# A change to a kernel

A Trainium2 kernel in raw Bass. Each change is traced through the code before it is run; then its result is given, and at the end why.

## The inputs

From the reference program:

~~~python
kernel_name = 'mk_pixart_seq_d4_seqx_r4_32abc5'
~~~

The reference program's inputs, by name, type and shape:

~~~text
x: float32 [16, 256, 256]
cond_1024: float32 [16, 256]
ctx_1024: float32 [16, 77, 256]
mask_BxS2_bf1: bool [16, 77]
mask_SxS_bk0: bool [256, 256]
L0_xcond_adaLN_W: float32 [256, 2304]
L0_xcond_adaLN_b: float32 [2304]
L0_xcond_norm1_w: float32 [256]
L0_xcond_qkv_W: float32 [256, 768]
L0_xcond_attn_out_W: float32 [256, 256]
L0_xcond_normc_w: float32 [256]
L0_xcond_cq_W: float32 [256, 256]
L0_xcond_ck_W: float32 [256, 256]
L0_xcond_cv_W: float32 [256, 256]
L0_xcond_co_W: float32 [256, 256]
L0_xcond_norm2_w: float32 [256]
L0_xcond_mlp_W1: float32 [256, 1024]
L0_xcond_mlp_b1: float32 [1024]
L0_xcond_mlp_W2: float32 [1024, 256]
L0_xcond_mlp_b2: float32 [256]
L1_xcond_Wq: float32 [256, 256]
L1_xcond_bq: float32 [256]
L1_xcond_Wkv: float32 [256, 512]
L1_xcond_bkv: float32 [512]
L1_xcond_Wp: float32 [256, 256]
L1_xcond_bp: float32 [256]
L1_xcond_Wss_q: float32 [256, 512]
L1_xcond_bss_q: float32 [512]
L1_xcond_Wss_kv: float32 [256, 512]
L1_xcond_bss_kv: float32 [512]
L2_xcond_W_mod: float32 [256, 1536]
L2_xcond_b_mod: float32 [1536]
L2_xcond_W_qkv: float32 [256, 768]
L2_xcond_b_qkv: float32 [768]
L2_xcond_W_proj: float32 [256, 256]
L2_xcond_b_proj: float32 [256]
L2_xcond_W_qc: float32 [256, 256]
L2_xcond_b_qc: float32 [256]
L2_xcond_W_kvc: float32 [256, 512]
L2_xcond_b_kvc: float32 [512]
L2_xcond_W_cproj: float32 [256, 256]
L2_xcond_b_cproj: float32 [256]
L2_xcond_W_mlp1: float32 [256, 1024]
L2_xcond_b_mlp1: float32 [1024]
L2_xcond_W_mlp2: float32 [1024, 256]
L2_xcond_b_mlp2: float32 [256]
L3_xcond_ln1_w: float32 [512, 256]
L3_xcond_ln1_b: float32 [512]
L3_xcond_ln2_w: float32 [512, 256]
L3_xcond_ln2_b: float32 [512]
L3_xcond_ln3_w: float32 [512, 256]
L3_xcond_ln3_b: float32 [512]
L3_xcond_qkv_w: float32 [768, 256]
L3_xcond_sa_out_w: float32 [256, 256]
L3_xcond_q_w: float32 [256, 256]
L3_xcond_k_w: float32 [256, 256]
L3_xcond_v_w: float32 [256, 256]
L3_xcond_ca_out_w: float32 [256, 256]
L3_xcond_ffn_w1: float32 [1024, 256]
L3_xcond_ffn_b1: float32 [1024]
L3_xcond_ffn_w2: float32 [256, 1024]
L3_xcond_ffn_b2: float32 [256]
~~~

## The kernel

This version passes the check below. Parts that the changes do not touch are left out, as marked.

~~~python
from contextlib import ExitStack
import concourse.bass as bass
from concourse import mybir
F32 = mybir.dt.float32
F32R = mybir.dt.float32r
BF16 = mybir.dt.bfloat16
U8 = mybir.dt.uint8
ALU = mybir.AluOpType
ACT = mybir.ActivationFunctionType
AX_X = mybir.AxisListType.X
P = 128
B, S, D = 16, 256, 256
H, HD = 16, 16
CTX = 77
CTXP = CTX + 1
FF = 4 * D
TC = S // P
FC = D // P
FFC = FF // P
PAIRS = H // 2
SCALE = HD ** -0.5
MASKED = 2.0 ** 120
VW = 32
VC = HD + 1
HG = P // VW
NG = H // HG
HALVES = 2
PER_HALF = NG // HALVES
SLOTS = 6
# ... lines 30 to 35 left out
QUERIES = 4
# ... lines 37 to 75 stand in the diff
HOP = {"pe": 0.29, "act": 0.21, "dve": 0.14, "pool": 0.12, "sp": 0.1}
TABLE = 1.28
ISSUE = {"ldw": 2.5, "zq": 0.63, "lh": 1.26, "ll": 0.63, "sd": 0.63}
TILES = {"S": "rows", "ST": "rows", "W": "columns"}
# ... lines 80 to 82 left out
    whole, mask, context = blk.whole, 1 if blk.mask else 0, not blk.whole and j == 1
# ... lines 84 to 114 left out
    def __init__(self, job, k, blk, name, j, eng, after, fill):
        self.job, self.li, self.seq, self.slot = job, job // B, job % B, job % SLOTS
        self.k, self.blk, self.name, self.j, self.eng, self.fill = k, blk, name, j, eng, fill
        self.after = [a for a in after if a is not None]
        self.before, self.cost = [], cost(blk, name, j)
        self.takes, self.gives = rings_of(blk, name, j)
        self.buf = self.n = None
        self.prior, self.got, self.times = {}, {}, {}
def rings_of(blk, name, j):
    takes, gives = (), ()
# ... lines 125 to 152 left out
    if name == "ldx":
        takes += ("x_in",)
# ... lines 155 to 160 stand in the diff
    if name == "W" and j == NG - 1:
        gives += ("own",) if blk.whole else ("cross",)
    if name == "pv":
        takes, gives = takes + ("back",), gives + ("gen",)
# ... lines 165 to 173 left out
class Program:
    def __init__(self):
        self.step, self.steps, self.ends, self.weights = {}, [], {}, {}
        for job in range(len(LAYERS) * B):
            self.job_steps(job)
        for st in self.steps:
            for a in st.after:
                a.before.append(st)
        for st in reversed(self.steps):
            st.rank = st.cost + HOP[st.eng] + max([b.rank for b in st.before if b.job == st.job], default=0.0)
        self.run()
    def add(self, job, k, blk, name, j, eng, after, fill=None):
        st = Step(job, k, blk, name, j, eng, after, fill)
        self.step[job, k, name, j] = st
# ... lines 188 to 208 stand in the diff
            ln = add("ln", 0, "dve", [last, left])
            nx = add("nx", 0, "dve", [add("rs", 0, "pool", [ln])])
            xT = add("xT", 0, "pe", [nx])
            xe = add("xe", 0, "act", [xT], xT)
            xb = add("xb", 0, "pool", [nx, ready, gate, None if k else kept]) if blk.out_bias else None
# ... lines 214 to 226 stand in the diff
            up = add("up", j, "pe", [xe, ready])
            ups.append(add("ge", j, "act", [up], up))
        for c in range(TC):
# ... lines 230 to 242 stand in the diff
            qkv = add("qkv", 1, "pe", [xe, ready, qkv])
            keys = high_and_low(1, qkv)
# ... lines 245 to 260 stand in the diff
        for u in range(blk.uses):
            rows = add("S", u, "pe", queries + keys)
# ... lines 263 to 280 left out
        for h in range(HALVES if blk.whole else 1):
            atT = add("atT", h, "pe", divided[h:h + 1] if blk.whole else divided)
            joined.append(add("ae", h, "act", [atT], atT))
        out = add("out", 0, "pe", joined)
# ... lines 285 to 295 stand in the diff
        table, now, events, left = None, 0.0, [], len(self.steps)
        for st in self.steps:
# ... lines 298 to 312 left out
            was, self.tiles = self.tiles, TILES.get(st.name, "whole")
# ... lines 314 to 324 left out
        while left:
            started = False
            for eng in ENGINES:
                if busy[eng] > now + 1e-9:
                    continue
# ... lines 330 to 336 stand in the diff
                if st.name in loads:
# ... lines 338 to 389 left out
# ... lines 390 to 400 stand in the diff
def column(n):
    return n % (PAIRS // FC) * FC + n // (PAIRS // FC)
def dit_stack(nc, a):
    plan = Program()
    step = plan.step
    keep = ExitStack()
    with keep:
        def sb(name, shape, dt=F32, stack=keep):
            return stack.enter_context(nc.sbuf_tensor(name, shape, dt))
        def sem(name):
            return keep.enter_context(nc.semaphore(name))
        def per_slot(name, shape, dt=F32):
            return [sb(f"{name}{s}", shape, dt) for s in range(SLOTS)]
# ... lines 414 to 416 left out
        gen = [keep.enter_context(nc.psum_tensor(f"gen{b}", [P, 512], F32)) for b in range(GEN)]
# ... lines 418 to 422 left out
        b_qk = sb("b_qk", [P, 6, FC])
        mod_all = sb("mod_all", [P, B, N_MOD * 2 * FC])
        maskq = sb("maskq", [P, 2, TC * S], BF16)
        maskk = sb("maskk", [P, 2, TC * S], BF16)
# ... lines 427 to 429 left out
        x_dram = nc.dram_tensor("x_scratch", (B, S, D), F32, kind="Internal").ap()
        parts_dram = nc.dram_tensor("parts_scratch", (SLOTS, 3, P, 2, FC * S), F32, kind="Internal").ap()
# ... lines 432 to 453 left out
        adaln_loaded = {key: sem(f"adaln_loaded_{key}") for key in ("L0", "L1q", "L1kv", "L2", "L3a", "L3b", "L3c")}
# ... lines 455 to 467 left out
        with ExitStack() as pro:
# ... lines 469 to 471 left out
            ada = {"L0": sb("ada0", [P, FC, 9 * D], F32, pro), "L1q": sb("ada1q", [P, FC, 2 * D], F32, pro),
                   "L1kv": sb("ada1kv", [P, FC, 2 * D], F32, pro), "L2": sb("ada2", [P, FC, 6 * D], F32, pro),
                   "L3a": sb("ada3a", [P, FC, 2 * D], F32, pro), "L3b": sb("ada3b", [P, FC, 2 * D], F32, pro),
                   "L3c": sb("ada3c", [P, FC, 2 * D], F32, pro)}
# ... lines 476 to 479 left out
            gates = sb("gates", [B, N_GATE * D], F32, pro)
# ... lines 481 to 507 left out
            with nc.Block() as block:
# ... lines 509 to 591 left out
                def _(pe):
# ... lines 593 to 611 left out
                    for g, (key, col, silu) in enumerate(gate_src):
                        c = siluT if silu else condT
                        out = banks[g // 2][0:B, g % 2 * D:g % 2 * D + D]
                        for kc in range(FC):
                            pe.matmul(out, c[:, kc, :], ada[key][:, kc, col:col + D], start=kc == 0, stop=False)
# ... lines 617 to 626 stand in the diff
        gate = [sb(f"gate{i}", [P, D]) for i in range(GATES)]
        xhat = per_slot("xhat", [P, TC, D])
# ... lines 629 to 639 stand in the diff
        rstd = per_slot("rstd", [P, TC])
        c_stats = per_slot("c_stats", [CTX, 6])
        c_mean_var = per_slot("c_mean_var", [CTX, 2])
        c_var_eps = per_slot("c_var_eps", [CTX, 1])
# ... lines 644 to 647 left out
# ... lines 648 to 670 stand in the diff
        x_stored = slot_sems("x_stored")
        var_ready, rstd_ready, xhat_ready = (sem(n) for n in ("var_ready", "rstd_ready", "xhat_ready"))
        c_var_ready, c_rstd_ready, chat_ready = (sem(n) for n in ("c_var_ready", "c_rstd_ready", "chat_ready"))
        max_turned, hi_done, lo_done = (sem(n) for n in ("max_turned", "hi_done", "lo_done"))
        high_stored, low_stored, parts_placed = ([slot_sems(f"{n}{way}_") for way in range(3)]
                                                 for n in ("high_stored", "low_stored", "parts_placed"))
# ... lines 677 to 680 left out
        gen_full = [sem(f"gen_full{b}") for b in range(GEN)]
        gen_moved = [sem(f"gen_moved{b}") for b in range(GEN)]
        score_full = [sem(f"score_full{b}") for b in range(SCORES)]
        max_done = [sem(f"max_done{b}") for b in range(SCORES)]
# ... lines 685 to 707 stand in the diff
            return gen_full[fill.buf], fill.nf + 1
        def moved(fill):
            return gen_moved[fill.buf], fill.n + 1
        def score_filled(fill):
            return score_full[fill.buf], fill.nf + 1
# ... lines 713 to 719 stand in the diff
        def stored(job):
# ... lines 721 to 730 left out
        def queries_of(st):
# ... lines 732 to 737 stand in the diff
            return rows_ready[st.j][st.slot], 16 * st.nth_part
        def width(st):
            return FC * CTXP if way(st) == 2 else FC * S
        def wait_parts(eng, st):
            eng.wait_ge(*stored_high(of(st, "ph", st.j)))
            eng.wait_ge(*stored_low(of(st, "pw", st.j)))
        def way(st):
            return st.j if st.blk.whole or st.j == 0 else 2
# ... lines 746 to 751 left out
        def stored_low(pw):
# ... lines 753 to 760 stand in the diff
            return key_columns(t) if way(st) == 2 else t[:, :].rearrange("p (c k) -> p c k", c=FC)
        with nc.Block() as block:
            @block.sync
            def _(sp):
                def load_x(st):
# ... lines 766 to 771 left out
                    if st.li:
                        sp.wait_ge(*stored(st.job - B))
                    src = x_dram if st.li else a["x"]
                    sp.dma_start(x_in[buf][:, :, :], src[st.seq].rearrange("(c p) d -> p c d", p=P)).then_inc(x_loaded[buf], 16)
                def load_context(st):
# ... lines 777 to 785 stand in the diff
                    sp.dma_start(gate[buf][:, :], src).then_inc(gate_loaded[buf], 16)
# ... lines 787 to 792 stand in the diff
# ... lines 793 to 822 left out
                def store_x(st):
                    s = st.slot
                    sp.wait_ge(*moved(ends_in(st.job)))
                    dst = a["out"] if st.li == len(LAYERS) - 1 else x_dram
                    sp.dma_start(dst[st.seq].rearrange("(c p) d -> p c d", p=P), x[s][:, :, :]).then_inc(x_stored[s], 16)
                def load_weights(st):
# ... lines 829 to 836 stand in the diff
                    elif st.name == "ldc":
# ... lines 838 to 854 left out
                for s in range(SLOTS):
                    sp.wait_ge(x_stored[s], 16 * len(range(s, len(LAYERS) * B, SLOTS)))
            @block.tensor
            def _(pe):
# ... lines 859 to 867 stand in the diff
# ... lines 868 to 876 left out
                def project(out, xT, weight, cols):
                    for fc in range(FC):
                        mm = pe.matmul(out, xT[:, fc], weight[:, fc, cols], start=fc == 0, stop=fc == FC - 1)
                    return mm
# ... lines 881 to 898 left out
                def project_in(st):
                    s, blk, j = st.slot, st.blk, st.j
                    context = not blk.whole and j > 0
                    pe.wait_ge(*moved(of(st, "cT" if context else "xT")))
# ... lines 903 to 919 stand in the diff
                        for t in range(2):
                            rows, first = slice(64 * t, 64 * t + 64), 64 - 64 * half
# ... lines 922 to 1000 left out
                def transpose_output(st):
# ... lines 1002 to 1009 left out
                    mm.then_inc(gen_full[st.buf], 1)
                def project_out(st):
                    s, blk = st.slot, st.blk
                    for h in range(HALVES if blk.whole else 1):
# ... lines 1014 to 1020 stand in the diff
                    pe.wait_ge(*moved(of(st, "xT")))
                    wait_weights(st)
                    buf = fill(st)
# ... lines 1024 to 1030 stand in the diff
                    for j in range(FFC // 2):
# ... lines 1032 to 1038 stand in the diff
                        transpose_tokens(st)
# ... lines 1040 to 1060 left out
            def _(act):
# ... lines 1062 to 1070 left out
                        act.wait_ge(weighed, before.nth_all)
# ... lines 1072 to 1081 stand in the diff
                for st in plan.order["act"]:
                    s, blk, j = st.slot, st.blk, st.j
                    if st.name == "xe":
# ... lines 1085 to 1090 left out
                        ins.then_inc(gen_moved[st.fill.buf], 1)
                    elif st.name == "ce":
# ... lines 1093 to 1101 stand in the diff
                        if blk.whole:
# ... lines 1103 to 1140 left out
                    elif st.name == "ae":
                        act.wait_ge(*filled(st.fill))
                        chunks = chunks_of(blk, j)
# ... lines 1144 to 1152 stand in the diff
                        fn = ACT.Gelu_apprx_tanh if blk.gelu == "tanh" else ACT.Gelu
# ... lines 1154 to 1157 left out
            def _(pool):
                n_gated, read = 0, None
                for st in plan.order["pool"]:
# ... lines 1161 to 1164 left out
                    elif st.name == "crs":
                        pool.wait_ge(c_var_ready, of(st, "cl").nth_all)
                        pool.tensor_tensor(c_rstd[s][:, :], c_var_eps[s][:, :], minus_half[0:CTX, 0:1], ALU.pow).then_inc(c_rstd_ready, 1)
                    elif st.name == "xb":
# ... lines 1169 to 1176 stand in the diff
                                pool.wait_ge(biased, read.nth_all)
                            n_gated, read = n_gated + 1, st
                            pool.tensor_tensor(gated_bias[:, :], add[:, :], gate[gate_of(st)][:, :], ALU.mult).then_inc(gated, 1)
# ... lines 1180 to 1183 left out
            def _(dve):
# ... lines 1185 to 1189 left out
                def statistics(st):
# ... lines 1191 to 1198 left out
                    dve.memset(pause[:, :], 0.0)
# ... lines 1200 to 1206 stand in the diff
                    for c in range(TC):
                        ins = dve.tensor_scalar(xhat[s][:, c, :], src[:, c, :], mean_var[s][:, c, 0:1], rstd[s][:, c:c + 1],
                                                ALU.subtract, ALU.mult)
                    ins.then_inc(xhat_ready, 1)
                def context_statistics(st):
                    s, ctx = st.slot, of(st, "ldc")
                    dve.wait_ge(*loaded_context(ctx))
# ... lines 1214 to 1220 stand in the diff
                    dve.tensor_scalar(ctx[:, :], ctx[:, :], c_mean_var[s][:, 0:1], c_rstd[s][:, 0:1],
                                      ALU.subtract, ALU.mult).then_inc(chat_ready, 1)
                def turn(st):
# ... lines 1224 to 1236 left out
                    link(dve.tensor_tensor(other, other, table(st, sinT), ALU.mult))
# ... lines 1238 to 1248 stand in the diff
                    dve.wait_ge(hi_done, of(st, "hi", j).nth_all)
# ... lines 1250 to 1259 left out
                    else:
# ... lines 1261 to 1273 stand in the diff
                            dve.wait_ge(weighed, before.nth_all)
                        dve.tensor_tensor(v_cross[cross_of(st)][:, :, 0:HD], src, vb, ALU.add).then_inc(gen_moved[st.fill.buf], 1)
                        return
# ... lines 1277 to 1283 stand in the diff
                    ins.then_inc(gen_moved[st.fill.buf], 1)
# ... lines 1285 to 1369 left out
    def get(name):
        return np.ascontiguousarray(inputs[name])
# ... lines 1372 to 1389 left out
    mask = np.asarray(inputs["mask_SxS_bk0"])
# ... lines 1391 to 1423 left out
~~~

## The check

Each version is built for the chip and then run in the instruction-level simulator with its race detector on. The run must end, and the outputs must be finite and agree with the reference within bounds. A version can fail by a data race, a semaphore race, a deadlock, NaN or inf, wrong values, a read of memory that it has not written, or a refusal by the build. The simulator fills memory that was never written with NaN and refuses most reads of bytes that still belong to an earlier tile.

## Change 1, to the kernel above

~~~diff
--- before.py
+++ after.py
@@ -37,39 +37,33 @@
 CROSS = 3
 GATES = 2
 OWN = 2
-MAXIMA = 3
+MAXIMA = 2
 X_IN = 2
 CTX_IN = 2
+CTX_T = 2
 class Block:
-    def __init__(self, kind, mod=None, rope=False, mask=False, gate=None, qkv_bias=False, out_bias=False,
-                 ctx=None, ctx_mod=None, gelu=None):
-        self.kind, self.mod, self.rope, self.mask, self.gate = kind, mod, rope, mask, gate
-        self.qkv_bias, self.out_bias, self.ctx, self.ctx_mod, self.gelu = qkv_bias, out_bias, ctx, ctx_mod, gelu
+    def __init__(self, of, kind, area, eps, mod=None, rope=None, mask=False, gate=None, qk_bias=None, out_bias=False,
+                 ctx=None, ctx_mod=None, gelu=None, behind=None):
+        self.of, self.kind, self.area, self.eps, self.behind = of, kind, area, eps, behind
+        self.mod, self.rope, self.mask, self.gate = mod, rope, mask, gate
+        self.qk_bias, self.out_bias, self.ctx, self.ctx_mod, self.gelu = qk_bias, out_bias, ctx, ctx_mod, gelu
+        self.qkv_bias = qk_bias is not None
         self.whole = kind == "self"
         self.uses = PAIRS if self.whole else PAIRS // 2
         self.per_group = 2 if self.whole else 1
-class Layer:
-    def __init__(self, name, eps, rope_period, mod0, mods, gate0, gates, blocks):
-        self.name, self.eps, self.rope_period, self.blocks = name, eps, rope_period, blocks
-        self.mod0, self.mods, self.gate0, self.gates = mod0, mods, gate0, gates
-        self.kinds = [b.kind for b in blocks]
 LAYERS = [
-    Layer("L0", 1e-5, P, 0, 3, 0, 3, [
-        Block("self", mod=0, rope=True, mask=True, gate=0),
-        Block("cross", mod=1, gate=1, mask=True, ctx="raw"),
-        Block("mlp", mod=2, gate=2, out_bias=True, gelu="tanh")]),
-    Layer("L1", 1e-5, None, 3, 2, None, 0, [
-        Block("cross", mod=0, qkv_bias=True, out_bias=True, ctx="norm", ctx_mod=1)]),
-    Layer("L2", 1e-6, None, 5, 2, 3, 2, [
-        Block("self", mod=0, qkv_bias=True, out_bias=True, gate=0),
-        Block("cross", qkv_bias=True, out_bias=True, ctx="norm"),
-        Block("mlp", mod=1, gate=1, out_bias=True, gelu="tanh")]),
-    Layer("L3", 1e-5, S, 7, 3, None, 0, [
-        Block("self", mod=0, rope=True),
-        Block("cross", mod=1, rope=True, ctx="raw"),
-        Block("mlp", mod=2, out_bias=True, gelu="erf")]),
+    [Block("L0", "self", "A", 1e-5, mod=0, rope=P, mask=True, gate=0),
+     Block("L0", "cross", "B", 1e-5, mod=1, gate=1, mask=True, ctx="raw"),
+     Block("L0", "mlp", "M", 1e-5, mod=2, gate=2, out_bias=True, gelu="tanh")],
+    [Block("L1", "cross", "C", 1e-5, mod=3, qk_bias=0, out_bias=True, ctx="norm", ctx_mod=4, behind=(0, 0)),
+     Block("L2", "self", "A", 1e-6, mod=5, qk_bias=2, out_bias=True, gate=3),
+     Block("L2", "cross", "B", 1e-6, qk_bias=4, out_bias=True, ctx="norm"),
+     Block("L2", "mlp", "M", 1e-6, mod=6, gate=4, out_bias=True, gelu="tanh")],
+    [Block("L3", "self", "C", 1e-5, mod=7, rope=S),
+     Block("L3", "cross", "A", 1e-5, mod=8, rope=S, ctx="raw"),
+     Block("L3", "mlp", "M", 1e-5, mod=9, out_bias=True, gelu="erf")],
 ]
-KINDS = ["self", "cross", "mlp"]
+AREAS = ["A", "B", "C", "M"]
 N_MOD = 10
 N_GATE = 5
 ENGINES = ("pe", "act", "dve", "pool", "sp")
@@ -155,6 +149,10 @@
     if name == "ldc":
         takes += ("ctx_in",)
     if name == "cT":
+        takes += ("ctxT",)
+    if name == "qkv" and j == 2 and not blk.whole:
+        gives += ("ctxT",)
+    if name == "cT":
         gives += ("ctx_in",)
     if name == "W" and j % PER_HALF == 0:
         takes += ("gen",)
@@ -188,21 +186,22 @@
         self.steps.append(st)
         return st
     def load_weights(self, li):
-        for k, blk in enumerate(LAYERS[li].blocks):
-            before = [i for i in range(li) if blk.kind in LAYERS[i].kinds]
-            users = [self.ends[before[-1] * B + seq, blk.kind] for seq in range(B)] if before else []
-            self.weights[li, blk.kind] = self.add(li * B, k, blk, "ldw", 0, "sp", users)
+        for k, blk in enumerate(LAYERS[li]):
+            before = blk.behind or max(((i, n) for i in range(li + 1) for n in range(len(LAYERS[i]))
+                                        if (i, n) < (li, k) and LAYERS[i][n].area == blk.area), default=None)
+            users = [self.ends[before[0] * B + seq, before[1]] for seq in range(B)] if before else []
+            self.weights[li, k] = self.add(li * B, k, blk, "ldw", 0, "sp", users)
     def job_steps(self, job):
         li, seq = job // B, job % B
-        layer, first = LAYERS[li], LAYERS[li].blocks[0]
+        layer, first = LAYERS[li], LAYERS[li][0]
         if seq == 0:
             self.load_weights(li)
         left = self.ends.get((job - SLOTS, "job"))
         kept = self.ends.get((job - SLOTS, "stx"))
-        last = self.add(job, 0, first, "ldx", 0, "sp", [self.ends.get((job - B, "stx"))])
+        last = early = self.add(job, 0, first, "ldx", 0, "sp", [self.ends.get((job - B, "stx"))])
         gate_free = left
-        for k, blk in enumerate(layer.blocks):
-            ready = self.weights[li, blk.kind]
+        for k, blk in enumerate(layer):
+            ready = self.weights[li, k]
             def add(name, j, eng, after, fill=None):
                 return self.add(job, k, blk, name, j, eng, after, fill)
             gate = add("ldg", 0, "sp", [gate_free]) if blk.gate is not None else None
@@ -214,13 +213,14 @@
             if blk.kind == "mlp":
                 last = self.mlp_steps(add, xe, xb, ready)
             else:
-                last = self.attention_steps(add, blk, job, xe, [xb, gate, None if k else kept], ready)
-            self.ends[job, blk.kind] = last
+                last = self.attention_steps(add, blk, job, xe, [xb, gate, None if k else kept], ready, early)
+            self.ends[job, k] = last
+            early = xe
             gate_free = last if gate else gate_free
             if k == 0:
                 (xb or last).gives += ("x_in",)
         self.ends[job, "job"] = last
-        self.ends[job, "stx"] = self.add(job, len(layer.blocks) - 1, blk, "stx", 0, "sp", [last])
+        self.ends[job, "stx"] = self.add(job, len(layer) - 1, blk, "stx", 0, "sp", [last])
     def mlp_steps(self, add, xe, xb, ready):
         ups, last = [], None
         for j in range(FFC // 2):
@@ -230,13 +230,18 @@
             down = add("down", c, "pe", ups)
             last = add("res", c, "dve", [down, xb, last], down)
         return last
-    def attention_steps(self, add, blk, job, xe, ready_x, ready):
+    def attention_steps(self, add, blk, job, xe, ready_x, ready, early):
         def high_and_low(j, fill):
             value = add("rt", j, "dve", [fill], fill) if blk.rope else None
             high = add("hi", j, "act", [value or fill])
             low = add("lo", j, "dve", [high], None if blk.rope else fill)
             none = add("zq", j, "sp", [xe]) if j == 0 else None
-            return [add("lh", j, "sp", [add("ph", j, "act", [high]), none]), add("ll", j, "sp", [add("pw", j, "sp", [low]), none])]
+            before = () if blk.whole or j == 0 else self.ends.get((slot, "context"), ())
+            loads = [add("lh", j, "sp", [add("ph", j, "act", [high, *before]), none]), add("ll", j, "sp", [add("pw", j, "sp", [low, *before]), none])]
+            if not blk.whole and j:
+                self.ends[slot, "context"] = loads
+            return loads
+        slot = f"slot{job % SLOTS}"
         if blk.whole:
             qkv = add("qkv", 0, "pe", [xe, ready])
             queries = high_and_low(0, qkv)
@@ -245,16 +250,15 @@
             qkv = add("qkv", 2, "pe", [xe, ready, qkv])
             value = add("ve", 2, "dve" if blk.qkv_bias else "act", [qkv], qkv)
         else:
-            before = self.ends.get((job - SLOTS, "qkv2"))
-            ctx = add("ldc", 0, "sp", [])
+            ctx = add("ldc", 0, "sp", [early])
             if blk.ctx == "norm":
                 cl = add("cl", 0, "dve", [ctx])
                 ctx = add("cn", 0, "dve", [add("crs", 0, "pool", [cl])])
-            cT = add("cT", 0, "pe", [ctx, ready, before])
+            cT = add("cT", 0, "pe", [ctx, ready])
             ce = add("ce", 0, "act", [cT], cT)
             qkv = add("qkv", 1, "pe", [ce, ready])
             keys = high_and_low(1, qkv)
-            qkv = self.ends[job, "qkv2"] = add("qkv", 2, "pe", [ce, ready, qkv])
+            qkv = add("qkv", 2, "pe", [ce, ready, qkv])
             value = add("ve", 2, "dve" if blk.qkv_bias else "act", [qkv], qkv)
             queries = high_and_low(0, add("qkv", 0, "pe", [xe, ready]))
         n, maxima, exps = blk.uses // HALVES, [], []
@@ -285,11 +289,11 @@
         return add("res", 0, "dve", [out] + ready_x, out)
     def run(self):
         rings = {"gen": GEN, "score": SCORES, "back": BACKS, "hid": 1, "parts": PARTS, "turned": TURNED, "own": OWN,
-                 "max": MAXIMA, "queries": QUERIES, "cross": CROSS, "gates": GATES, "x_in": X_IN, "ctx_in": CTX_IN}
+                 "max": MAXIMA, "queries": QUERIES, "cross": CROSS, "gates": GATES, "x_in": X_IN, "ctx_in": CTX_IN, "ctxT": CTX_T}
         empty = {ring: [(b, None) for b in range(n)] for ring, n in rings.items()}
         probs, held, taken, signals, emptied, given = [(b, None) for b in range(PROBS)], {}, {}, {}, {}, {}
         owner, issued, halves = None, 0, []
-        busy, loads = {eng: 0.0 for eng in ENGINES}, {"ldx": 0, "ldc": 0}
+        busy, loads = {eng: 0.0 for eng in ENGINES}, {"ldx": 0}
         could = {eng: [] for eng in ENGINES}
         missing = {st: len(st.after) for st in self.steps}
         self.order, self.tiles = {eng: [] for eng in ENGINES}, "whole"
@@ -330,7 +334,7 @@
                 can = [st for st in could[eng] if startable(st)]
                 if not can:
                     continue
-                st = min(can, key=lambda st: (9 * st.job - st.rank - 2 * (eng == "pe" and TILES.get(st.name, "whole") == self.tiles), 0))
+                st = min(can, key=lambda st: (12 * st.job - st.rank - 4 * (eng == "pe" and TILES.get(st.name, "whole") == self.tiles), 0))
                 could[eng].remove(st)
                 self.order[eng].append(st)
                 started = True
@@ -390,11 +394,11 @@
         for order in self.order.values():
             seen = {}
             for st in order:
-                for key in ((st.name, st.slot, st.j), (st.name, st.slot), st.name, (st.name, "rope", st.blk.rope),
+                for key in ((st.name, st.slot, st.j), (st.name, st.slot), st.name, (st.name, "rope", bool(st.blk.rope)),
                             (st.name, st.slot, "way", st.j, st.blk.whole or st.j == 0)):
                     seen[key] = seen.get(key, 0) + 1
                 st.nth_part, st.nth, st.nth_all = seen[st.name, st.slot, st.j], seen[st.name, st.slot], seen[st.name]
-                st.nth_rope = seen[st.name, "rope", st.blk.rope]
+                st.nth_rope = seen[st.name, "rope", bool(st.blk.rope)]
                 st.nth_way = seen[st.name, st.slot, "way", st.j, st.blk.whole or st.j == 0]
 def chunks_of(blk, h):
     return [h] if blk.whole else list(range(FC))
@@ -617,10 +621,11 @@
                         mm = pe.matmul(out, ones16[:, :], gate_bias[:, g * D:g * D + D], start=False, stop=True)
                         if g % 2 or g == N_GATE - 1:
                             mm.then_inc(gate_sum_done, 1)
-        w = {"qkv": sb("w_qkv", [P, FC, 3 * D]), "so": sb("w_so", [P, FC, D]), "cq": sb("w_cq", [P, FC, D]),
-             "ckv": sb("w_ckv", [P, FC, 2 * D]), "co": sb("w_co", [P, FC, D]),
-             "w1": sb("w_w1", [P, FC, FF]), "w2": sb("w_w2", [P, FFC, D])}
-        bias = {key: sb(f"b_{key}", [P, D]) for key in ("qkv", "so", "ckv", "co", "b2")}
+        shapes = {"q": [P, FC, D], "kv": [P, FC, 2 * D], "out": [P, FC, D], "w1": [P, FC, FF], "w2": [P, FFC, D]}
+        w = {area: {part: sb(f"w_{part}{area}", shapes[part]) for part in (("w1", "w2") if area == "M" else ("q", "kv", "out"))}
+             for area in AREAS if area != "C"}
+        w["C"] = {"q": maskk[:, :, :].bitcast(F32), "kv": sb("w_kvC", shapes["kv"]), "out": maskq[:, :, :].bitcast(F32)}
+        bias = {key: sb(f"b_{key}", [P, D]) for key in ("qkv", "so", "ckv", "co", "b2", "ckv1", "co1")}
         b1 = sb("b_b1", [P, FFC])
         x_in = [sb(f"x_in{i}", [P, TC, D]) for i in range(X_IN)]
         x = per_slot("x", [P, TC, D])
@@ -629,11 +634,11 @@
         xnT = per_slot("xnT", [P, FC, S])
         at, delta, atT = xhat, xhat, xnT
         ctx_in = [sb(f"ctx_in{i}", [CTX, D]) for i in range(CTX_IN)]
-        ctxT = per_slot("ctxT", [P, FC, CTX])
+        ctxT = [sb(f"ctxT{i}", [P, FC, CTX]) for i in range(CTX_T)]
         q_stack = [sb(f"q_stack{i}", [P, PAIRS, S], F32R) for i in range(QUERIES)]
         maxT = [sb(f"maxT{i}", [4 * PAIRS, TC, P], F32R) for i in range(MAXIMA)]
         row_max = per_slot("row_max", [P, TC, H])
-        rsum = per_slot("rsum", [P, TC, H])
+        rsum = row_max
         stats = per_slot("stats", [P, TC, 6])
         mean_var = per_slot("mean_var", [P, TC, 2])
         var_eps = per_slot("var_eps", [P, TC])
@@ -648,23 +653,19 @@
         hT = sb("hT", [P, FFC, S])
         oT = [sb(f"oT{i}", [P, PER_HALF, S]) for i in range(BACKS)]
         probs = [sb(f"probs{b}", [P, 4, S]) for b in range(PROBS)]
-        weight_loads = [
-            {"qkv": ["L0_qkv"], "so": ["L0_so"], "cq": ["L0_cq"], "ckv": ["L0_ck", "L0_cv"], "co": ["L0_co"],
-             "w1": ["L0_w1"], "w2": ["L0_w2"]},
-            {"cq": ["L1_cq"], "ckv": ["L1_ckv"], "co": ["L1_co"]},
-            {"qkv": ["L2_qkv"], "so": ["L2_so"], "cq": ["L2_cq"], "ckv": ["L2_ckv"], "co": ["L2_co"],
-             "w1": ["L2_w1"], "w2": ["L2_w2"]},
-            {"qkv": ["L3_qkv"], "so": ["L3_so"], "cq": ["L3_cq"], "ckv": ["L3_ck", "L3_cv"], "co": ["L3_co"],
-             "w1": ["L3_w1"], "w2": ["L3_w2"]}]
-        bias_loads = [
-            {"b2": "L0_b2", "b1": "L0_b1"},
-            {"ckv": "L1_bkv", "co": "L1_bo"},
-            {"qkv": "L2_bqkv", "so": "L2_bso", "ckv": "L2_bkv", "co": "L2_bo", "b2": "L2_b2", "b1": "L2_b1"},
-            {"b2": "L3_b2", "b1": "L3_b1"}]
-        block_of = {"qkv": "self", "so": "self", "cq": "cross", "ckv": "cross", "co": "cross", "w1": "mlp", "w2": "mlp",
-                    "b2": "mlp", "b1": "mlp"}
-        out_bias = {"self": "so", "cross": "co", "mlp": "b2"}
-        w_loaded = {kind: sem(f"w_loaded_{kind}") for kind in KINDS}
+        weight_loads = {("L0", "self"): ["L0_qkv", "L0_so"], ("L0", "cross"): ["L0_cq", "L0_ck", "L0_cv", "L0_co"],
+                        ("L0", "mlp"): ["L0_w1", "L0_w2"],
+                        ("L1", "cross"): ["L1_cq", "L1_ckv", "L1_co"],
+                        ("L2", "self"): ["L2_qkv", "L2_so"], ("L2", "cross"): ["L2_cq", "L2_ckv", "L2_co"],
+                        ("L2", "mlp"): ["L2_w1", "L2_w2"],
+                        ("L3", "self"): ["L3_qkv", "L3_so"], ("L3", "cross"): ["L3_cq", "L3_ck", "L3_cv", "L3_co"],
+                        ("L3", "mlp"): ["L3_w1", "L3_w2"]}
+        bias_loads = {("L0", "mlp"): {"b2": "L0_b2", "b1": "L0_b1"},
+                      ("L1", "cross"): {"ckv": "L1_bkv", "co": "L1_bo"},
+                      ("L2", "self"): {"qkv": "L2_bqkv", "so": "L2_bso"}, ("L2", "cross"): {"ckv": "L2_bkv", "co": "L2_bo"},
+                      ("L2", "mlp"): {"b2": "L2_b2", "b1": "L2_b1"},
+                      ("L3", "mlp"): {"b2": "L3_b2", "b1": "L3_b1"}}
+        w_loaded = {area: sem(f"w_loaded_{area}") for area in AREAS}
         x_loaded = [sem(f"x_loaded{i}") for i in range(X_IN)]
         ctx_loaded = [sem(f"ctx_loaded{i}") for i in range(CTX_IN)]
         gate_loaded = [sem(f"gate_loaded{i}") for i in range(GATES)]
@@ -685,23 +686,38 @@
         exp_done = [sem(f"exp_done{b}") for b in range(SCORES)]
         weighed = sem("weighed")
         dve_link = sem("dve_link")
-        def weight_dmas(li, kind):
-            out = []
-            for key, names in weight_loads[li].items():
-                if block_of[key] == kind:
-                    width = w[key].shape[2] // len(names)
-                    for i, name in enumerate(names):
-                        out.append((w[key][:, :, i * width:(i + 1) * width], a[name].rearrange("(c p) n -> p c n", p=P)))
-            for key, name in bias_loads[li].items():
-                if block_of[key] == kind:
-                    if key == "b1":
-                        out.append((b1[:, :], a[name]))
-                    else:
-                        n = a[name].shape[0]
-                        out.append((bias[key][:, :], a[name][n - D:n].partition_broadcast(P)))
-            return out
-        loads_through = {kind: [16 * sum(len(weight_dmas(j, kind)) for j in range(li + 1)) for li in range(len(LAYERS))]
-                         for kind in KINDS}
+        def weight_dmas(blk):
+            out, tiles = [], w[blk.area]
+            names = weight_loads[blk.of, blk.kind]
+            wide = [a[name].rearrange("(c p) n -> p c n", p=P) for name in names]
+            if blk.kind == "mlp":
+                out += [(tiles["w1"], wide[0]), (tiles["w2"], wide[1])]
+            elif blk.whole:
+                out += [(tiles["q"], wide[0][:, :, 0:D]), (tiles["kv"], wide[0][:, :, D:3 * D]), (tiles["out"], wide[1])]
+            else:
+                out.append((tiles["q"], wide[0]))
+                width = 2 * D // (len(names) - 2)
+                for i, src in enumerate(wide[1:-1]):
+                    out.append((tiles["kv"][:, :, i * width:(i + 1) * width], src))
+                out.append((tiles["out"], wide[-1]))
+            for key, name in bias_loads.get((blk.of, blk.kind), {}).items():
+                if key == "b1":
+                    out.append((b1, a[name]))
+                else:
+                    n = a[name].shape[0]
+                    out.append((bias_tile(blk, key), a[name][n - D:n].partition_broadcast(P)))
+            return [(dst[:, :] if len(dst.shape) == 2 else dst[:, :, :], src) for dst, src in out]
+        def bias_tile(blk, key):
+            return bias[key + "1" if blk.of == "L1" else key]
+        def out_bias_of(blk):
+            return bias_tile(blk, {"self": "so", "cross": "co", "mlp": "b2"}[blk.kind])
+        counted, loads_through = dict.fromkeys(AREAS, 0), {}
+        for blocks in LAYERS:
+            for blk in blocks:
+                counted[blk.area] += 16 * len(weight_dmas(blk))
+                loads_through[blk] = counted[blk.area]
+        def weights_loaded(blk):
+            return w_loaded[blk.area], loads_through[blk]
         def of(st, name, j=0):
             return step[st.job, st.k, name, j]
         def filled(fill):
@@ -713,7 +729,7 @@
         def x_of(st):
             return x_in[of(st, "ldx").got["x_in"]] if st.k == 0 else x[st.slot]
         def x_step(st):
-            blk = LAYERS[st.li].blocks[st.k - 1]
+            blk = LAYERS[st.li][st.k - 1]
             return step[st.job, st.k - 1, "down", TC - 1] if blk.kind == "mlp" else step[st.job, st.k - 1, "out", 0]
         def ends_in(job):
             return plan.ends[job, "job"].fill
@@ -732,6 +748,8 @@
             return q_stack[of(st, "zq").got["queries"]]
         def cross_of(st):
             return of(st, "qkv", 1).got["cross"]
+        def context_of(st):
+            return of(st, "cT").got["ctxT"]
         def own(st):
             return of(st, "qkv", 1).got["own"]
         def rows_placed(st):
@@ -753,8 +771,10 @@
             return low_stored[way(pw)][pw.slot], 16 * pw.nth_way
         def placed(low):
             return parts_placed[way(low)][low.slot], 16 * (3 if low.j else 4) * low.nth_way
+        def placed_before(st):
+            return parts_placed[2][st.slot], 16 * 3 * (st.nth_way - 1)
         def qk_bias_of(st):
-            return b_qk[:, (0 if st.li == 1 else 2 if st.blk.whole else 4) + st.j, :]
+            return b_qk[:, st.blk.qk_bias + st.j, :]
         def key_columns(t):
             return t[:, 0:FC * CTXP].rearrange("p (c k) -> p c k", c=FC)[:, :, 0:CTX]
         def by_chunk(st, t):
@@ -777,9 +797,11 @@
                     buf, freed = st.got["ctx_in"], st.prior["ctx_in"]
                     if freed is not None:
                         sp.wait_ge(*filled(freed))
+                    if st.k:
+                        sp.wait_ge(*moved(step[st.job, st.k - 1, "xT", 0]))
                     sp.dma_start(ctx_in[buf][:, :], a["ctx"][st.seq]).then_inc(ctx_loaded[buf], 16)
                 def load_gate(st):
-                    buf, at_col = st.got["gates"], (LAYERS[st.li].gate0 + st.blk.gate) * D
+                    buf, at_col = st.got["gates"], st.blk.gate * D
                     if st.prior["gates"] is not None:
                         sp.wait_ge(*moved(st.prior["gates"].fill))
                     src = gates_dram[st.seq, at_col:at_col + D].partition_broadcast(P)
@@ -787,6 +809,8 @@
                 def store_low(st):
                     n = width(st)
                     sp.wait_ge(*lo_finished(of(st, "lo", st.j)))
+                    if way(st) == 2 and st.nth_way > 1:
+                        sp.wait_ge(*placed_before(st))
                     sp.dma_start(parts_dram[st.slot, way(st), :, 1, 0:n], parts_of(st).bitcast(F32)[:, 1, 0:n]).then_inc(low_stored[way(st)][st.slot], 16)
                 def rows_of(st):
                     stack = (lambda: queries_of(st), lambda: k_self[own(st)], lambda: k_cross[cross_of(st)])[way(st)]()
@@ -829,8 +853,8 @@
                     if st.after:
                         done = max(st.after, key=lambda res: res.nth_all)
                         sp.wait_ge(*moved(done.fill))
-                    for dst, src in weight_dmas(st.li, st.blk.kind):
-                        sp.dma_start(dst, src).then_inc(w_loaded[st.blk.kind], 16)
+                    for dst, src in weight_dmas(st.blk):
+                        sp.dma_start(dst, src).then_inc(w_loaded[st.blk.area], 16)
                 for st in plan.order["sp"]:
                     if st.name == "ldx":
                         load_x(st)
@@ -859,9 +883,9 @@
                 pe.wait_ge(init_done, 1)
                 loaded = {}
                 def wait_weights(st):
-                    if loaded.get(st.blk.kind) != st.li:
-                        loaded[st.blk.kind] = st.li
-                        pe.wait_ge(w_loaded[st.blk.kind], loads_through[st.blk.kind][st.li])
+                    if loaded.get(st.blk.area) != st.blk:
+                        loaded[st.blk.area] = st.blk
+                        pe.wait_ge(*weights_loaded(st.blk))
                 def fill(st):
                     if st.n:
                         pe.wait_ge(gen_moved[st.buf], st.n)
@@ -903,17 +927,16 @@
                     wait_weights(st)
                     buf = fill(st)
                     if j < 2:
-                        weight, at_col = (w["qkv"], j * D) if blk.whole else (w["ckv"], 0) if context else (w["cq"], 0)
-                        xT, out = ctxT[s] if context else xnT[s], by_chunk(st, buf)
+                        weight, xT, out = w[blk.area]["kv" if j else "q"], ctxT[context_of(st)] if context else xnT[s], by_chunk(st, buf)
                         for c in range(FC):
-                            cols = slice(at_col + c * P, at_col + c * P + P)
+                            cols = slice(c * P, c * P + P)
                             for fc in range(FC):
                                 mm = pe.matmul(out[:, c, :], weight[:, fc, cols], xT[:, fc, :], start=fc == 0, stop=fc == FC - 1)
                     elif context:
-                        mm = project(buf[0:CTX, 0:D], ctxT[s], w["ckv"], slice(D, 2 * D))
+                        mm = project(buf[0:CTX, 0:D], ctxT[context_of(st)], w[blk.area]["kv"], slice(D, 2 * D))
                     else:
                         for c in range(TC):
-                            mm = project(buf[:, c * D:c * D + D], xnT[s][:, :, c * P:c * P + P], w["qkv"], slice(2 * D, 3 * D))
+                            mm = project(buf[:, c * D:c * D + D], xnT[s][:, :, c * P:c * P + P], w[blk.area]["kv"], slice(D, 2 * D))
                     mm.then_inc(gen_full[st.buf], 1)
                 def add_mask(buf, mask):
                     for half in range(2):
@@ -1014,7 +1037,7 @@
                         pe.wait_ge(*moved(of(st, "atT", h)))
                     buf = fill(st)
                     for c in range(TC):
-                        mm = project(buf[:, c * D:c * D + D], atT[s][:, :, c * P:c * P + P], w["so" if blk.whole else "co"], slice(0, D))
+                        mm = project(buf[:, c * D:c * D + D], atT[s][:, :, c * P:c * P + P], w[blk.area]["out"], slice(0, D))
                     mm.then_inc(gen_full[st.buf], 1)
                 def mlp_up(st):
                     s, j = st.slot, st.j
@@ -1024,7 +1047,7 @@
                     for i in range(2):
                         col = (2 * j + i) * P
                         for fc in range(FC):
-                            mm = pe.matmul(buf[:, i * S:i * S + S], w["w1"][:, fc, col:col + P], xnT[s][:, fc, :],
+                            mm = pe.matmul(buf[:, i * S:i * S + S], w["M"]["w1"][:, fc, col:col + P], xnT[s][:, fc, :],
                                            start=fc == 0, stop=fc == FC - 1)
                     mm.then_inc(gen_full[st.buf], 1)
                 def mlp_down(st):
@@ -1032,7 +1055,7 @@
                         pe.wait_ge(*moved(of(st, "up", j)))
                     buf, c = fill(st), st.j
                     for j in range(FFC):
-                        mm = pe.matmul(buf[:, 0:D], hT[:, j, c * P:c * P + P], w["w2"][:, j, :], start=j == 0, stop=j == FFC - 1)
+                        mm = pe.matmul(buf[:, 0:D], hT[:, j, c * P:c * P + P], w["M"]["w2"][:, j, :], start=j == 0, stop=j == FFC - 1)
                     mm.then_inc(gen_full[st.buf], 1)
                 for st in plan.order["pe"]:
                     if st.name == "xT":
@@ -1072,10 +1095,12 @@
                 def store_high(st):
                     n = width(st)
                     act.wait_ge(hi_done, of(st, "hi", st.j).nth_all)
+                    if way(st) == 2 and st.nth_way > 1:
+                        act.wait_ge(*placed_before(st))
                     act.dma_start(parts_dram[st.slot, way(st), :, 0, 0:n], parts_of(st).bitcast(F32)[:, 0, 0:n]).then_inc(high_stored[way(st)][st.slot], 16)
                 def modulated(st, out, buf, pair, width, stride):
                     for fc in range(FC):
-                        col = (LAYERS[st.li].mod0 + pair) * 2 * FC + fc
+                        col = pair * 2 * FC + fc
                         ins = act.activation(out[:, fc, :], buf[:, fc * stride:fc * stride + width], ACT.Identity,
                                              bias=mod_all[:, st.seq, col + FC:col + FC + 1], scale=mod_all[:, st.seq, col:col + 1])
                     return ins
@@ -1093,9 +1118,9 @@
                         act.wait_ge(*filled(st.fill))
                         buf = gen[st.fill.buf]
                         if blk.ctx_mod is not None:
-                            ins = modulated(st, ctxT[s], buf, blk.ctx_mod, CTX, P)
+                            ins = modulated(st, ctxT[context_of(st)], buf, blk.ctx_mod, CTX, P)
                         else:
-                            ins = act.copy(ctxT[s][:, :, :], buf[:, 0:FC * P].rearrange("p (f t) -> p f t", f=FC)[:, :, 0:CTX])
+                            ins = act.copy(ctxT[context_of(st)][:, :, :], buf[:, 0:FC * P].rearrange("p (f t) -> p f t", f=FC)[:, :, 0:CTX])
                         ins.then_inc(gen_moved[st.fill.buf], 1)
                     elif st.name == "ve":
                         act.wait_ge(*filled(st.fill))
@@ -1144,9 +1169,9 @@
                         src = gen[st.fill.buf][:, 0:len(chunks) * S].rearrange("p (f t) -> p f t", t=S)
                         act.copy(atT[s][:, chunks[0]:chunks[-1] + 1, :], src).then_inc(gen_moved[st.fill.buf], 1)
                     elif st.name == "ge":
-                        if loaded[0] != st.li:
-                            loaded[0] = st.li
-                            act.wait_ge(w_loaded["mlp"], loads_through["mlp"][st.li])
+                        if loaded[0] != blk:
+                            loaded[0] = blk
+                            act.wait_ge(*weights_loaded(blk))
                         if st.prior.get("hid") is not None:
                             act.wait_ge(*filled(st.prior["hid"]))
                         act.wait_ge(*filled(st.fill))
@@ -1169,8 +1194,8 @@
                         pool.wait_ge(xhat_ready, of(st, "nx").nth_all)
                         if st.k == 0 and st.job >= SLOTS:
                             pool.wait_ge(*stored(st.job - SLOTS))
-                        pool.wait_ge(w_loaded[blk.kind], loads_through[blk.kind][st.li])
-                        add = bias[out_bias[blk.kind]]
+                        pool.wait_ge(*weights_loaded(blk))
+                        add = out_bias_of(blk)
                         if blk.gate is not None:
                             pool.wait_ge(*loaded_gate(st))
                             if read is not None:
@@ -1200,7 +1225,7 @@
                     for c in range(TC):
                         ins = dve.bn_aggr(mean_var[s][:, c, :], stats[s][:, c, :])
                     link(ins)
-                    dve.tensor_scalar(var_eps[s][:, :], mean_var[s][:, :, 1], LAYERS[st.li].eps, None, ALU.add).then_inc(var_ready, 1)
+                    dve.tensor_scalar(var_eps[s][:, :], mean_var[s][:, :, 1], st.blk.eps, None, ALU.add).then_inc(var_ready, 1)
                 def normalise(st):
                     s, src = st.slot, x_of(st)
                     dve.wait_ge(rstd_ready, of(st, "rs").nth_all)
@@ -1214,7 +1239,7 @@
                     link(dve.bn_stats(c_stats[s][:, :], ctx_in[ctx.got["ctx_in"]][:, :]))
                     dve.memset(pause[:, :], 0.0)
                     link(dve.bn_aggr(c_mean_var[s][:, :], c_stats[s][:, :]))
-                    dve.tensor_scalar(c_var_eps[s][:, :], c_mean_var[s][:, 1:2], LAYERS[st.li].eps, None, ALU.add).then_inc(c_var_ready, 1)
+                    dve.tensor_scalar(c_var_eps[s][:, :], c_mean_var[s][:, 1:2], st.blk.eps, None, ALU.add).then_inc(c_var_ready, 1)
                 def context_normalise(st):
                     s, ctx = st.slot, ctx_in[of(st, "ldc").got["ctx_in"]]
                     dve.wait_ge(c_rstd_ready, of(st, "crs").nth_all)
@@ -1238,11 +1263,11 @@
                     dve.wait_ge(*moved(fill))
                     dve.tensor_tensor(value, value, other, ALU.add).then_inc(rotated, 1)
                 def by_period(st, t):
-                    return key_columns(t) if way(st) == 2 else t[:, :].rearrange("p (r k) -> p r k", k=LAYERS[st.li].rope_period)
+                    return key_columns(t) if way(st) == 2 else t[:, :].rearrange("p (r k) -> p r k", k=st.blk.rope)
                 def table(st, t):
                     if way(st) == 2:
                         return t[:, 0:CTX].unsqueeze(1).to_broadcast([P, FC, CTX])
-                    period = LAYERS[st.li].rope_period
+                    period = st.blk.rope
                     return t[:, 0:period].unsqueeze(1).to_broadcast([P, FC * S // period, period])
                 def low_part(st):
                     s, j, high, low = st.slot, st.j, by_chunk(st, parts_of(st)[:, 0, :]).bitcast(F32), by_chunk(st, parts_of(st)[:, 1, :])
@@ -1261,13 +1286,13 @@
                         ins = dve.tensor_tensor(low, bank, high, ALU.subtract)
                     ins.then_inc(gen_moved[st.fill.buf], 1)
                 def wait_bias(st):
-                    dve.wait_ge(w_loaded[st.blk.kind], loads_through[st.blk.kind][st.li])
+                    dve.wait_ge(*weights_loaded(st.blk))
                 def values(st):
                     s = st.slot
                     dve.wait_ge(*filled(st.fill))
                     wait_bias(st)
                     if not st.blk.whole:
-                        vb = bias["ckv"][0:CTX, :].rearrange("p (h d) -> p h d", d=HD)
+                        vb = bias_tile(st.blk, "ckv")[0:CTX, :].rearrange("p (h d) -> p h d", d=HD)
                         src = gen[st.fill.buf][0:CTX, 0:D].rearrange("p (h d) -> p h d", d=HD)
                         before = of(st, "qkv", 1).prior["cross"]
                         if before is not None:
@@ -1277,7 +1302,7 @@
                     before = of(st, "qkv", 1).prior["own"]
                     if before is not None:
                         dve.wait_ge(weighed, before.nth_all)
-                    vb = bias["qkv"][:, :].rearrange("p (h d) -> p h d", d=HD)
+                    vb = bias_tile(st.blk, "qkv")[:, :].rearrange("p (h d) -> p h d", d=HD)
                     for c in range(TC):
                         src = gen[st.fill.buf][:, c * D:c * D + D].rearrange("p (h d) -> p h d", d=HD)
                         ins = dve.tensor_tensor(v_self[own(st)][:, c, :, 0:HD], src, vb, ALU.add)
~~~

### Trace

1. The hunks in order.
   - Constants: `MAXIMA` 3 to 2, new `CTX_T = 2`. The `Layer` class goes. `LAYERS` becomes three lists, with L1 and L2 fused into one four-block job, and each block gets a weight area A, B, C or M.
   - `rings_of`: ring "ctxT", taken by `cT` and given by context `qkv` 2.
   - `load_weights`, `job_steps`: keyed by (li, k), with `behind` and `early`.
   - `attention_steps`: context `ph`/`pw` depend on the slot's previous context loads, and `ldc` depends on `early`.
   - `run`: new ring, "ldc" no longer paced, new priorities. `nth_rope` is keyed by bool.
   - Tiles: `w` per area, with C's "q" and "out" over `maskk` and `maskq`. New biases `ckv1`, `co1`. `ctxT` has two buffers, and `rsum = row_max`.
   - Loads: `weight_dmas(blk)`, and `w_loaded` per area.
   - Engines: `placed_before` waits, an added wait in `load_context`, and block-based operands, eps, period, mod and gate columns.

2. Index constants. Old `mod0 + mod` gives L0 0,1,2; L1 3 and ctx 4; L2 5,6; L3 7,8,9. The new blocks carry exactly these. Old gate columns were 0,1,2 for L0 and 3+0, 3+1 for L2; the new ones are 0,1,2,3,4. The `b_qk` base was 0 for L1, 2 for whole and 4 otherwise; the new `qk_bias` is 0,2,4. Eps is 1e-5 for L1 and 1e-6 for L2, now per block. Rope was `P` for L0 self and `S` for both L3 attentions, unchanged. L0 cross has `rope=None`, as its default False before. All match.

3. Weight areas by hand.
   - li=0: nothing lies before A, B or M.
   - li=1: k=0 is C with `behind=(0, 0)`, a truthy tuple, so the users are `ends[seq, 0]`. k=1 (A) finds (0,0), k=2 (B) finds (0,1), k=3 (M) finds (0,2).
   - li=2: C finds (1,0), A (1,1), M (1,3).
   - `before[0]` is always less than li, so every `self.ends[before[0] * B + seq, before[1]]` exists when read. No KeyError arises.

4. Are C's views the right size? `maskk` is [128, 2, 512] BF16, 2048 bytes per partition. As F32 it is [128, 2, 256], equal to `[P, FC, D]`. "kv" has its own tile. The DMA and the PE matmul operand are both SBUF F32, 4-byte aligned. `weight_dmas` ends with `dst[:, :, :]` on a tile or an AP of rank three and `dst[:, :]` on rank two, so b1 and the biases fit. For L3 self, `wide[0][:, :, 0:D]` goes to "q" and `D:3 * D` to "kv" (512 columns), matching the readers' `slice(D, 2 * D)` for values and columns 0..255 for keys.

5. Does the C load overwrite the mask too early? `load_weights` does `done = max(st.after, key=lambda res: res.nth_all)` and waits `moved(done.fill)`. That is the last L0 self `res` in DVE order. Each `res` follows its `out`, hence the softmax and the score matmuls that add the mask. Earlier `res` instructions precede it on DVE, which the Trainium skill describes as strict FIFO. So all sixteen self blocks have finished with the masks. L0 cross also has `mask=True`; whether its mask reads `maskq`/`maskk` stands in left-out lines. The masks are 512 columns wide, the self layout of TC*S, and context keys are 77 wide, which points to another tile for cross but does not prove it. This stays a residual risk.

6. Semaphore counts. L0 self has 3 DMAs, so `w_loaded_A` waits for 48. L0 cross has q, two kv halves and out, 4 DMAs, 64. In `weight_dmas`, `len(names) - 2` is 2 for four names (width 256) and 1 for three (width 512). L1 cross has 3 plus two biases, 80. A later load of an area is issued only after the earlier block's last `res`, so two generations never share the count in flight. PE's `loaded.get(area) != st.blk` waits once per generation. L1's biases live in `ckv1`, `co1` and are not touched by L2's B load, which may run while L1 is still in use.

7. `ctxT` with two buffers. Writer: `ce` on ACT. Readers: context `qkv` 1 and 2 on PE. Third use: `cT` takes a buffer given by an earlier `qkv` 2. Both are PE steps, and matmuls complete in program order by the Trainium skill's TensorE page. `ce` waits `filled(st.fill)`, the later `cT`, so the old reads are complete before ACT writes. Every reader uses `context_of(st)`, which is `cT`'s grant. The removed `before` edge on the same slot is replaced by this ring. Closed.

8. `parts_dram[slot, 2]` is now used by two cross blocks of one job. The second block's keys could be stored while the first's are read, so what orders them? In both stores: `if way(st) == 2 and st.nth_way > 1`, wait `parts_placed[2][slot]` at `16 * 3 * (st.nth_way - 1)`. `placed` counts 3 DMAs per j=1 load, so use 2 waits 48 and use 3 waits 96. The nth loads cannot add early, since they wait for these stores, so the total is exact. The plan has matching edges, `[high, *before]` and `[low, *before]`, so the static order contains producer before waiter and adds no cycle. `slot` is assigned before `high_and_low` is called.

9. `load_context` for k=2 waits `moved(step[job, 1, "xT", 0])`, which is ACT's `xe` of block 1. The plan has `early = xe`, the same step. That `xe` follows the end of L1 cross, so context buffers, statistics tiles and the job's ring holdings of the first cross are finished before the second takes its own. For k=0 the dependency is `ldx`, earlier on the same SP order. No circular wait.

10. `rsum = row_max`. Could a sum overwrite a maximum still needed? `maxT` has 4*PAIRS = 32 rows, enough for every head of a block at once, and exponentials need the turned maxima. Sums come after `W`, which needs the exponentials. Half 0 may divide before half 1's maxima are turned; whether the two overlap then stands in left-out lines. Likely they do not overlap. The next block's maxima depend on this block's `res`.

11. Block order in a job. L1 cross is k=0 and reads `x_in`. L2 self is k=1, and `x_of` gives `x[slot]`, with `x_step` returning block 0's `out`. `store_x` writes `a["out"]` only at li=2, and the DRAM round trip is kept for li 0 and 1. L2's `gate_free` chain starts at `left` and moves to k=1's `res`, then to k=3's. `ge` compares `loaded[0] != blk`, which is true on first use whatever its start value.

12. Space per partition. Attention weights go from 16384 to 20480 bytes (+4096) and biases add 2048. `ctxT` falls 4*616 = 2464, `maxT` 1024, `max_tok` 256, `rsum` 6*128 = 768. The net is +1632 bytes. The growth is small and the total cannot be formed. Fewer `MAXIMA` could stall the planner's greedy schedule, but releases lie downstream within one block and no cycle is visible.

13. Weighing. No printed line yields a fault. The riskiest access is the DMA of L1 weights into `maskk`/`maskq`, closed for self by the wait on the last L0 self `res`. Residual doubt lies with the hidden cross mask, the `row_max` alias, and total SBUF space. The explicit `behind` and `placed_before` cover the hazards that fusion creates. The forecast is that the version passes.

Verdict before the run: it passes the check (chance of passing: 79 in 100).

### Result

The version passed the check. It also gave the right result on a Trainium2 chip.

## Why change 1 passed

A near version failed with a data race:

~~~text
RaceCondition: Single-core race (core 0)
WRITE(parts_scratch) without proper synchronization with prior op READ(parts_scratch) that updates parts_placed2_4 to 176, but this WRITE only waited on parts_placed2_4 >= 144. Both are SDMA packets (numbered per (queue, engine) ring, over the whole run, in the order their producers registered them): prior is packets on HWDGE queue of SP (qSPDynamicHW) engines 0,1,2,3,4,5,6,7,8,9,10,11,12,13,14,15 (#632 on engine 0); current is packets on HWDGE queue of Activation (qActDynamicHW) engines 0,1,2,3,4,5,6,7,8,9,10,11,12,13,14,15 (#86 on engine 0): different DMA queues, and nothing but a waited sem [cut]
[cut]
~~~

From that version to this one (the hunks that bear on the fault; 2 others are left out):

~~~diff
--- before.py
+++ after.py
@@ -237,5 +237,10 @@
             low = add("lo", j, "dve", [high], None if blk.rope else fill)
             none = add("zq", j, "sp", [xe]) if j == 0 else None
-            return [add("lh", j, "sp", [add("ph", j, "act", [high]), none]), add("ll", j, "sp", [add("pw", j, "sp", [low]), none])]
+            before = () if blk.whole or j == 0 else self.ends.get((slot, "context"), ())
+            loads = [add("lh", j, "sp", [add("ph", j, "act", [high, *before]), none]), add("ll", j, "sp", [add("pw", j, "sp", [low, *before]), none])]
+            if not blk.whole and j:
+                self.ends[slot, "context"] = loads
+            return loads
+        slot = f"slot{job % SLOTS}"
         if blk.whole:
             qkv = add("qkv", 0, "pe", [xe, ready])
@@ -767,4 +772,6 @@
         def placed(low):
             return parts_placed[way(low)][low.slot], 16 * (3 if low.j else 4) * low.nth_way
+        def placed_before(st):
+            return parts_placed[2][st.slot], 16 * 3 * (st.nth_way - 1)
         def qk_bias_of(st):
             return b_qk[:, st.blk.qk_bias + st.j, :]
@@ -801,4 +810,6 @@
                     n = width(st)
                     sp.wait_ge(*lo_finished(of(st, "lo", st.j)))
+                    if way(st) == 2 and st.nth_way > 1:
+                        sp.wait_ge(*placed_before(st))
                     sp.dma_start(parts_dram[st.slot, way(st), :, 1, 0:n], parts_of(st).bitcast(F32)[:, 1, 0:n]).then_inc(low_stored[way(st)][st.slot], 16)
                 def rows_of(st):
@@ -1085,4 +1096,6 @@
                     n = width(st)
                     act.wait_ge(hi_done, of(st, "hi", st.j).nth_all)
+                    if way(st) == 2 and st.nth_way > 1:
+                        act.wait_ge(*placed_before(st))
                     act.dma_start(parts_dram[st.slot, way(st), :, 0, 0:n], parts_of(st).bitcast(F32)[:, 0, 0:n]).then_inc(high_stored[way(st)][st.slot], 16)
                 def modulated(st, out, buf, pair, width, stride):
~~~

The easiest place to break was `parts_dram[st.slot, way(st), ...]` at way 2. Cross blocks that use a slot share that DRAM area, and a fused job now has two.

In the near version neither store waited for the previous loads from the area. The message names a write on the Activation queue, which matches the DMA in `store_high`. It had waited only for `parts_placed2_4 >= 144`, while a read on the SP queue was still to raise it to 176. With three DMAs of 16 per use, 144 is three uses. 176 is the second DMA of the fourth, so that use ends at 192 and the write most likely belongs to the fifth.

`placed_before` gives `16 * 3 * (st.nth_way - 1)`, 192 for use five. Both stores now wait on it, and `[high, *before]` and `[low, *before]` put the loads into the plan first. The deciding rule is in the Trainium skill's DMA page: nothing orders DMAs on different hardware queues, such as those of SP and Activation here, except a completion semaphore waited to its full count. The message says the same.

The starting kernel has no such wait in its stores and passes. The lines that protected it are not all printed. There each job had at most one cross block, and `cT` depended on the `qkv` 2 of `job - SLOTS`, which likely helped.

The trace in hindsight. The forecast was right. Step 8 decided it: it found the reuse of `parts_dram[slot, 2]`, the waits of 48 and 96 for uses two and three, and the plan edges. The near run confirms that this guard is needed, for the high store at least. The recount in step 12 holds: 4096 + 2048 - 2464 - 1024 - 256 - 768 = 1632 bytes.

Step 5 on the L0 cross mask and step 10 on `rsum = row_max` rested on left-out lines and a guess. The passing run found no fault from either, nor from the space that step 12 could not total or from the smaller `MAXIMA`. The chip's right result agrees.

To carry over. When a change makes more blocks reuse one DRAM scratch area, check that each new store is ordered, by its own wait or through a chain of waits, behind the full completion count of the previous reads, counted per use of the area, and that the static plan places those reads first.
